# A change to a kernel

A Trainium2 kernel in Tile for eight cores. Each change is traced through the code before it is run; then its result is given, and at the end why.

## The reference

~~~python
import numpy as np
import jax
import jax.numpy as jnp
def _softmax(x, axis=-1):
    return jax.nn.softmax(x, axis=axis)
def _gelu(x):
    return jax.nn.gelu(x, approximate=True)
def _silu(x):
    return jax.nn.silu(x)
def _sigmoid(x):
    return jax.nn.sigmoid(x)
def _layernorm(x, axis=-1, eps=1e-05):
    m = jnp.mean(x, axis=axis, keepdims=True)
    v = jnp.var(x, axis=axis, keepdims=True)
    return (x - m) / jnp.sqrt(v + eps)
def _scatter_add(tgt, idx, src, axis=0):
    return tgt.at[idx].add(src)
def _segment_sum(src, seg, n):
    return jax.ops.segment_sum(src, seg, n)
kernel_name = 'mk_macaron_d1_jaxref_r8_1f7e15'
def setup_float32(seed: int=0):
    np.random.seed(seed)
    _w = jnp.asarray
    def _L0_attn_setup():
        import jax, jax.numpy as jnp
        import numpy as np
        from math import log2, floor
        HEADS = 16
        DIM_HEAD = 64
        SCALE = DIM_HEAD ** (-0.5)
        def _get_slopes(heads):
            def pow2_slopes(n):
                start = 2 ** (-2 ** (-(log2(n) - 3)))
                return [start * start ** i for i in range(n)]
            if log2(heads).is_integer():
                return pow2_slopes(heads)
            c = 2 ** floor(log2(heads))
            return pow2_slopes(c) + pow2_slopes(2 * c)[0::2][:heads - c]
        key = jax.random.key(0)
        k1, k2, k3 = jax.random.split(key, 3)
        b, n, dim = (2, 256, 128)
        inner = HEADS * DIM_HEAD
        x = jax.random.normal(k1, (b, n, dim), dtype=jnp.float32)
        w_qkv = jax.random.normal(k2, (dim, 3 * inner), dtype=jnp.float32) * dim ** (-0.5)
        w_out = jax.random.normal(k3, (inner, dim), dtype=jnp.float32) * inner ** (-0.5)
        b_out = jnp.zeros((dim,), dtype=jnp.float32)
        return {'x': x, 'w_qkv': w_qkv, 'w_out': w_out, 'b_out': b_out}
    _L0_attn_in = _L0_attn_setup()
    def _L0_ffn_setup():
        import jax, jax.numpy as jnp
        import numpy as np
        import math
        BETA = 0.9
        THRESHOLD = 1.0
        NUM_STEPS = 5
        ALPHA = 2.0
        @jax.custom_vjp
        def spike_fn(u):
            return (u > 0).astype(u.dtype)
        def _spike_fwd(u):
            return (spike_fn(u), u)
        def _spike_bwd(u, g):
            s = jnp.pi / 2.0 * ALPHA * u
            return (g * (ALPHA / 2.0) / (1.0 + s * s),)
        spike_fn.defvjp(_spike_fwd, _spike_bwd)
        key = jax.random.key(0)
        k1, k2, k3 = jax.random.split(key, 3)
        n_embd = 128
        x = jax.random.normal(k1, (4, 256, n_embd), dtype=jnp.float32)
        W_fc = jax.random.normal(k2, (4 * n_embd, n_embd), dtype=jnp.float32) / math.sqrt(n_embd)
        W_proj = jax.random.normal(k3, (n_embd, 4 * n_embd), dtype=jnp.float32) / math.sqrt(4 * n_embd)
        return {'x': x, 'W_fc': W_fc, 'W_proj': W_proj}
    _L0_ffn_in = _L0_ffn_setup()
    _d = {'L0_attn_x': _L0_attn_in['x'], 'L0_attn_w_qkv': _L0_attn_in['w_qkv'], 'L0_attn_w_out': _L0_attn_in['w_out'], 'L0_attn_b_out': _L0_attn_in['b_out'], 'L0_ffn_W_fc': _L0_ffn_in['W_fc'], 'L0_ffn_W_proj': _L0_ffn_in['W_proj']}
    _x0 = _d['L0_attn_x']
    _d['L0_attn_x'] = jax.random.normal(jax.random.fold_in(jax.random.key(0), 1), (16, 512, 128), dtype=_x0.dtype)
    del _x0
    return _d
def reference_float32(L0_attn_x, L0_attn_w_qkv, L0_attn_w_out, L0_attn_b_out, L0_ffn_W_fc, L0_ffn_W_proj):
    def _L0_attn_ref(x, w_qkv, w_out, b_out):
        import jax, jax.numpy as jnp
        import numpy as np
        from math import log2, floor
        HEADS = 16
        DIM_HEAD = 64
        SCALE = DIM_HEAD ** (-0.5)
        def _get_slopes(heads):
            def pow2_slopes(n):
                start = 2 ** (-2 ** (-(log2(n) - 3)))
                return [start * start ** i for i in range(n)]
            if log2(heads).is_integer():
                return pow2_slopes(heads)
            c = 2 ** floor(log2(heads))
            return pow2_slopes(c) + pow2_slopes(2 * c)[0::2][:heads - c]
        b, n, _ = x.shape
        qkv = x @ w_qkv
        q, k, v = jnp.split(qkv, 3, axis=-1)
        def to_heads(t):
            return t.reshape(b, n, HEADS, DIM_HEAD).transpose(0, 2, 1, 3)
        q, k, v = map(to_heads, (q, k, v))
        q = q * SCALE
        sim = jnp.einsum('bhid,bhjd->bhij', q, k)
        slopes = jnp.asarray(_get_slopes(HEADS), dtype=sim.dtype)[:, None, None]
        i = jnp.arange(n)
        rel = -jnp.abs(i[None, :] - i[:, None]).astype(sim.dtype)
        sim = sim + rel[None, :, :] * slopes
        causal = jnp.triu(jnp.ones((n, n), dtype=bool), 1)
        mask_value = -jnp.finfo(sim.dtype).max
        sim = jnp.where(causal, mask_value, sim)
        attn = jax.nn.softmax(sim, axis=-1)
        out = jnp.einsum('bhij,bhjd->bhid', attn, v)
        out = out.transpose(0, 2, 1, 3).reshape(b, n, HEADS * DIM_HEAD)
        return out @ w_out + b_out
    def _L0_ffn_ref(x, W_fc, W_proj):
        import jax, jax.numpy as jnp
        import numpy as np
        import math
        BETA = 0.9
        THRESHOLD = 1.0
        NUM_STEPS = 5
        ALPHA = 2.0
        @jax.custom_vjp
        def spike_fn(u):
            return (u > 0).astype(u.dtype)
        def _spike_fwd(u):
            return (spike_fn(u), u)
        def _spike_bwd(u, g):
            s = jnp.pi / 2.0 * ALPHA * u
            return (g * (ALPHA / 2.0) / (1.0 + s * s),)
        spike_fn.defvjp(_spike_fwd, _spike_bwd)
        h = jnp.square(jax.nn.relu(jnp.einsum('bsd,fd->bsf', x, W_fc)))
        y = jnp.einsum('bsf,df->bsd', h, W_proj)
        def step(mem, _):
            reset = jax.lax.stop_gradient(spike_fn(mem - THRESHOLD))
            mem_new = BETA * mem + y - reset * THRESHOLD
            spk = spike_fn(mem_new - THRESHOLD)
            return (mem_new, spk)
        mem0 = jnp.zeros_like(y)
        _, spks = jax.lax.scan(step, mem0, None, length=NUM_STEPS)
        return jnp.sum(spks, axis=0) / NUM_STEPS
    x = L0_attn_x
    x = x + 0.5 * _L0_ffn_ref(_layernorm(x, axis=-1), L0_ffn_W_fc, L0_ffn_W_proj)
    x = x + _L0_attn_ref(_layernorm(x, axis=-1), L0_attn_w_qkv, L0_attn_w_out, L0_attn_b_out)
    x = x + 0.5 * _L0_ffn_ref(_layernorm(x, axis=-1), L0_ffn_W_fc, L0_ffn_W_proj)
    return x
_drawn_inputs = setup_float32
def setup_float32(seed=0):
    import zlib
    import numpy as np
    out = dict(_drawn_inputs(seed))
    spreads = {'L0_attn_b_out': (0.0, 0.1)}
    factors = {}
    for name, (base, spread) in spreads.items():
        noise = np.random.default_rng([zlib.crc32(name.encode()), seed]).standard_normal(out[name].shape)
        drawn = base * np.exp(spread * noise) if base else spread * noise
        out[name] = jnp.asarray(drawn.astype(out[name].dtype))
    for name, factor in factors.items():
        out[name] = (out[name] * factor).astype(out[name].dtype)
    return out
def setup_inputs():
    return {k: jnp.asarray(v).astype(jnp.bfloat16) for k, v in setup_float32(0).items()}
def reference(**inputs):
    out = reference_float32(**{k: v.astype(jnp.float32) for k, v in inputs.items()})
    return jax.tree.map(lambda v: v.astype(jnp.bfloat16), out)
~~~

## The kernel

This version passes the check below. Parts that the changes do not touch are left out, as marked.

~~~python
import math
from contextlib import ExitStack
import numpy as np
import ml_dtypes
import concourse.bass as bass
import concourse.tile as tile
from concourse import mybir
BF = mybir.dt.bfloat16
F32 = mybir.dt.float32
OP = mybir.AluOpType
ACTF = mybir.ActivationFunctionType
NCORES = 8
H = 16
LIM0 = 1.0
DH = 64
D = 128
NTOK = 512
EPS = 1e-5
VW = 66
HV = 4
def input_shard_spec():
    return {"L0_attn_x": (("core_a", "core_b", "hbm"), None, None)}
def _slopes():
    start = 2.0 ** (-(2.0 ** -(math.log2(H) - 3)))
    return [start * start**i for i in range(H)]
def _spikes(y):
    mem, cnt, reset = 0.0, 0, 0.0
    for _ in range(5):
        reset = 1.0 if mem > 1.0 else 0.0
        mem = 0.9 * mem + y - reset
        cnt += 1 if mem > 1.0 else 0
    return cnt
def _lif_thresholds():
    ts = []
    for k in range(1, 6):
        lo, hi = 0.0, 3.0
        for _ in range(80):
            mid = 0.5 * (lo + hi)
            if _spikes(mid) >= k:
                hi = mid
            else:
                lo = mid
        ts.append(hi)
    return ts
def _alibi_weights():
    sl = np.array(_slopes())
    w = np.zeros((128, 4, H))
    jl = np.arange(128)[:, None]
    for jb in range(4):
        w[:, jb, :HV] = np.exp(sl[None, :HV] * (jl - 127) + 40.0)
        w[:, jb, HV:] = np.exp(sl[None, HV:] * (jb * 128 + jl - 511) + 40.0)
    return w
ENG = ("PE", "ACT", "DVE", "POOL")
UNITS = [(0, 0), (0, 1), (1, 0), (1, 1)]
ANY = ["m", "o", "s"]
MASK_DVE = False
SPLIT_A = [False, False, False, False]
FUSED_A = [False, False, False, False]
FUSED_C = [False, False, False, False]
SPLIT_C = [False, False, False, True]
RSTD_ACT = ["a00", "a00n", "a01", "a01n", "a10", "a11", "a10n", "a11n", "c00", "c01", "c10", "c11"]
MERGE_O = False
WARM = 6
SLOTS = {"m": 2, "o": 2, "s": 2, "x": 2, "p": 4, "h": 3, "r": 4, "t": 2}
XN_ACT = []
NORM2 = [[], [], [], []]
READY = {"x0": 2400.0, "x1": 3300.0, "wfc": 2950.0, "ident": 3100.0, "wpj": 3800.0, "wk": 4600.0, "wq": 5400.0, "alibi": 5600.0,
         "wv": 6300.0, **{f"warm{i}": 7000.0 + 650.0 * i for i in range(14)}, "cap": 6500.0, "wout": 7800.0}
SWITCH = 109.0
PRIO = None
PICK = None
class Buf:
    def __init__(self, pools, shape, dt):
        self.pools, self.shape, self.dt = pools, shape, dt
        self.left, self.pool, self.t = 0, None, None
class Op:
    __slots__ = ("alts", "reads", "writes", "bufs", "prio", "cp", "start", "eng", "n", "r")
    def __init__(self, alts, reads, writes, bufs, prio):
        self.alts, self.reads, self.writes, self.bufs, self.prio = alts, reads, writes, bufs, prio
        for b in bufs:
            b.left += 1
def _lat(src, dst):
    if src == dst:
        return {"PE": 0.0, "DVE": 125.0, "ACT": 140.0, "POOL": 100.0}[src]
    return 230.0 if src == "PE" else 190.0
def is_s(o):
    return o.writes[0][0] == "S" and "PE" in o.alts
def plan(ops, ready, slots, prio, pick):
    writer = {}
    for i, o in enumerate(ops):
        o.n, o.r = i, None
        for w in o.writes:
            writer[w] = o
    users = {}
    for o in ops:
        for r in o.reads:
            users.setdefault(r, []).append(o)
    need = {o.n: len({r for r in o.reads if r in writer}) for o in ops}
    topo = [o for o in ops if need[o.n] == 0]
    for o in topo:
# ... lines 101 to 104 left out
    for o in reversed(topo):
        tail = 0.0
        for w in o.writes:
            for v in users.get(w, ()):
                tail = max(tail, v.cp + 150.0)
        o.cp = tail + min(c for c, _ in o.alts.values())
    for o in ops:
        o.prio = prio[o.n] if prio else 15000.0 * o.prio[1] - o.cp
        if pick and pick[o.n] >= 0:
            e = list(o.alts)[pick[o.n]]
            o.alts = {e: o.alts[e]}
    done = {k: (t, None) for k, t in ready.items()}
    missing = {o.n: len({r for r in o.reads if r not in done}) for o in ops}
    free = {e: 0.0 for e in ENG}
    avail = {p: [0.0] * n for p, n in slots.items()}
# ... lines 120 to 125 left out
    def rdy(o, e):
        if o.r is None:
            o.r = {q: max([done[k][0] + (_lat(done[k][1], q) if done[k][1] else 0.0) for k in o.reads], default=0.0) for q in o.alts}
        return o.r[e]
    n_done, last_s = 0, False
    while n_done < len(ops):
        nxt = float("inf")
        progress = False
        for e in ENG:
            if free[e] > t:
                nxt = min(nxt, free[e])
                continue
            first = None
            for o in pend + [None]:
                if e == "PE" and first is not None:
                    if o is None or o.prio > first.prio + 1500.0:
                        o = first
                    elif is_s(o) != last_s:
                        continue
                if o is None:
                    break
                if e not in o.alts:
                    continue
                r = rdy(o, e)
                if r > t:
                    nxt = min(nxt, r)
                    continue
                c = o.alts[e][0]
                better = False
                for e2, (c2, _) in o.alts.items():
                    if e2 != e and max(t, free[e2], rdy(o, e2)) + c2 < t + c - 1:
                        better = True
                if better:
                    continue
                need = [b for b in o.bufs if id(b) not in held]
                pick, ok = {}, True
                used = {}
                for b in need:
                    found = None
                    for p in b.pools:
                        cand = [s for s in range(len(avail[p])) if avail[p][s] <= t and (p, s) not in used]
                        if cand:
                            found = (p, cand[0])
                            break
                        for v in avail[p]:
                            if t < v < float("inf"):
                                nxt = min(nxt, v)
                    if not found:
                        ok = False
                        break
                    used[found] = 1
                    pick[id(b)] = found
                if not ok:
                    continue
                if e == "PE":
                    if first is None and is_s(o) != last_s:
                        first = o
                        continue
                    c += SWITCH if is_s(o) != last_s else 0.0
                    last_s = is_s(o)
# ... lines 186 to 197 left out
                for w in o.writes:
                    done[w] = (t + c, e)
                    for v in users.get(w, ()):
                        missing[v.n] -= 1
                pend = [q for q in pend if q is not o]
                new = {v.n: v for w in o.writes for v in users.get(w, ()) if missing[v.n] == 0 and not hasattr(v, "start")}
                pend = sorted(pend + [v for v in new.values() if v not in pend], key=lambda q: q.prio)
                out.append(o)
                n_done += 1
                progress = True
                nxt = min(nxt, free[e])
                break
        if not progress:
            if nxt == float("inf"):
                raise RuntimeError(f"stuck at {t}: {[(q.reads, q.writes, [b.pools for b in q.bufs], q.alts.keys()) for q in pend][:12]} {avail}")
            t = nxt
    return sorted(out, key=lambda o: (o.start, o.n)), max(free.values())
def kernel(tc, ins, outs):
    nc = tc.nc
    x, wqkv, wout = ins["L0_attn_x"], ins["L0_attn_w_qkv"], ins["L0_attn_w_out"]
    bout, wfc, wproj = ins["L0_attn_b_out"], ins["L0_ffn_W_fc"], ins["L0_ffn_W_proj"]
    out = outs[0]
    thr = _lif_thresholds()
    sl = _slopes()
    aw = _alibi_weights()
    ident_d = nc.inline_tensor(np.eye(128).astype(ml_dtypes.bfloat16), name="ident_c")
    dec = np.zeros((128, 3, HV))
    for d in range(3):
        for h in range(HV):
            dec[:, d, h] = np.exp(-128.0 * (d + 1) * sl[h])
    aw_d = nc.inline_tensor(np.concatenate([aw.reshape(128, 64), dec.reshape(128, 12)], axis=1).astype(np.float32), name="alibi_c")
    ii, jj = np.arange(NTOK)[:, None], np.arange(NTOK)[None, :]
    rel_np = np.where(jj <= ii, jj - ii, -1e30).astype(np.float32).reshape(4, 128, NTOK).transpose(1, 0, 2).reshape(128, -1)
    rel_d = nc.inline_tensor(np.ascontiguousarray(rel_np), name="rel_c")
    slp_d = nc.inline_tensor(np.tile(np.array(sl, np.float32), (128, 1)), name="slopes_c")
    cap_np = np.where(np.arange(128)[None, :] >= np.arange(128)[:, None], 3.0e38, 0.0)
    cap_d = nc.inline_tensor(np.tile(cap_np, (1, 2)).astype(ml_dtypes.bfloat16), name="cap_c")
    pid_groups = [list(range(NCORES))]
    units = UNITS
    last = units[-1]
    with (
        tc.sbuf_pool(name="const", bufs=1) as cp,
        tc.sbuf_pool(name="big", bufs=1) as bp,
        tc.sbuf_pool(name="safe", bufs=1) as sfp,
        ExitStack() as slot_pools,
    ):
        slot = {(p, i): slot_pools.enter_context((tc.psum_pool if p in "mos" else tc.sbuf_pool)(name=f"{p}{i}", bufs=1))
                for p, n in SLOTS.items() for i in range(n)}
        ps_m, ps_s = slot["m", 0], slot["s", 0]
        xs = bp.tile([128, 2, 2, 2, D], BF, name="xs")
        ident = cp.tile([128, 128], BF, name="ident")
        wfc_s = cp.tile([128, 4, D], BF, name="wfc_s")
        wpj_s = cp.tile([128, 512], BF, name="wpj_s")
        wqkv_s = cp.tile([128, 3072], BF, name="wqkv_s")
        alc = cp.tile([128, 76], F32, name="alc")
        cap = cp.tile([128, 2, 128], BF, name="cap")
        wout_s = cp.tile([128, 8, D], BF, name="wout_s")
        bias = cp.tile([1, D], BF, name="bias")
        row1 = cp.tile([1, 128], BF, name="row1")
        mhalf = cp.tile([128, 2], F32, name="mhalf")
        epsc = cp.tile([128, 2], F32, name="epsc")
        alibi = alc[:, 0:64].rearrange("p (a b) -> p a b", b=H)
        decay = alc[:, 64:76].rearrange("p (a b) -> p a b", b=HV)
        nc.scalar.preload_act_table_set("natural_log_exp_and_others")
        nc.sync.dma_start(out=xs[:, 0], in_=x[0].rearrange("(h p k) d -> p h k d", p=128, k=2))
        nc.sync.dma_start(out=wfc_s[:], in_=wfc.rearrange("(p k) d -> p k d", k=4))
        nc.sync.dma_start(out=ident[:], in_=ident_d[:, :])
        nc.sync.dma_start(out=xs[:, 1], in_=x[1].rearrange("(h p k) d -> p h k d", p=128, k=2))
        nc.sync.dma_start(out=wpj_s[:], in_=wproj[:, :])
        for i in (1, 0):
            nc.sync.dma_start(out=wqkv_s[:, i * 1024:(i + 1) * 1024], in_=wqkv[:, i * 1024:(i + 1) * 1024])
        nc.sync.dma_start(out=alc[:], in_=aw_d[:, :])
        nc.sync.dma_start(out=wqkv_s[:, 2048:3072], in_=wqkv[:, 2048:3072])
        if MASK_DVE:
            nc.sync.dma_start(out=cap[:].rearrange("p a b -> p (a b)"), in_=cap_d[:, :])
        nc.sync.dma_start(out=bias[:], in_=bout[:].unsqueeze(0))
        nc.sync.dma_start(out=wout_s[:], in_=wout.rearrange("(k p) d -> p k d", p=128))
        nc.gpsimd.memset(epsc[:, 0:1], EPS)
        nc.gpsimd.memset(epsc[:, 1:2], 100.0 * EPS)
        nc.gpsimd.memset(mhalf[:], -0.5)
        nc.gpsimd.memset(row1[:], 1.0)
        zero = cp.tile([128, 512], BF, name="zero")
        nc.vector.memset(zero[:], 0.0)
        warm = ps_s.tile([128, 512], F32, name="s0")
        for _ in range(WARM):
            nc.tensor.matmul(warm[:], zero[:, 0:128], zero[:], start=True, stop=True)
        wfcT = cp.tile([128, 4, 128], BF, name="wfcT")
        wpjT = cp.tile([128, 4, 128], BF, name="wpjT")
        QT = [bp.tile([128, 8, NTOK], BF, name=f"QT{b}") for b in range(2)]
        KT = [bp.tile([128, 8, NTOK], BF, name=f"KT{b}") for b in range(2)]
        VA = [bp.tile([128, 4, H, VW], BF, name=f"VA{b}") for b in range(2)]
        VX = [[bp.tile([128, 3 - jb, HV, VW], BF, name=f"VX{b}_{jb}") for jb in range(3)] for b in range(2)]
        def per_unit(shape, dt, name):
            return {u: bp.tile(shape, dt, name=f"{name}{u[0]}{u[1]}") for u in units}
        x0 = per_unit([128, 2, D], F32, "x0_")
        x1 = per_unit([128, 2, D], F32, "x1_")
        x2 = per_unit([128, 2, D], F32, "x2_")
        x3 = per_unit([128, 2, D], F32, "x3_")
        xT2 = per_unit([128, 256], BF, "xT2_")
        mine = per_unit([128, 2, D], BF, "mine")
        every = per_unit([128, 8, 2 * D], BF, "every")
        O = per_unit([128, 8, 2, 2, DH], BF, "O")
        RC = per_unit([128, 8, 2, 2, 2], F32, "RC")
        floor = cp.tile([128, 4, H], F32, name="floor")
        viol = cp.tile([128, 4, 2], F32, name="viol")
        fl = cp.tile([128, 4, 2], F32, name="fl")
        ones = cp.tile([128, 1], F32, name="ones")
        fl_mine = cp.tile([1, 8], F32, name="fl_mine")
        fl_every = cp.tile([1, 8, 8], F32, name="fl_every")
        fl_sum = cp.tile([1, 1], F32, name="fl_sum")
        fl_int = cp.tile([1, 1], mybir.dt.int32, name="fl_int")
# ... lines 309 to 312 left out
        def op(prio, alts, reads, writes, bufs=()):
            ops.append(Op(alts, list(reads), list(writes), list(bufs), prio))
        def tl(buf):
            if buf.t is None:
                buf.t = slot[buf.pool].tile(buf.shape, buf.dt, name=f"{buf.pool[0]}{buf.pool[1]}")
            return buf.t
        def copy_alts(fn, act, dve):
            return {"ACT": (act, lambda: fn(nc.scalar.copy)), "DVE": (dve, lambda: fn(nc.vector.tensor_copy))}
        def o_prep():
            for name, srcf, dst in (("wfcT", lambda k: wfc_s[:, k], wfcT), ("wpjT", lambda k: wpj_s[:].rearrange("d (p k) -> d k p", k=4)[:, k], wpjT)):
                pb = Buf(ANY, [128, 4, 128], BF)
                def tr(pb=pb, srcf=srcf):
                    for k in range(4):
                        nc.tensor.transpose(tl(pb)[:, k], srcf(k), ident[:])
                op(("A", 0), {"PE": (430, tr)}, [name[:3], "ident"], [name + "_p"], [pb])
                op(("A", 0), copy_alts(lambda c, pb=pb, dst=dst: c(out=dst[:], in_=tl(pb)[:]), 478, 598), [name + "_p"], [name], [pb])
            for b in range(2):
# ... lines 330 to 333 left out
        def o_warm():
            for i in range(14):
                wb = Buf(["s"], [128, 512], F32)
                op(("G", 0), {"PE": (265, lambda wb=wb: nc.tensor.matmul(tl(wb)[:], zero[:, 0:128], zero[:], start=True, stop=True))},
                   [f"warm{i}"], [f"warmed{i}"], [wb])
        def parts(split):
            return [(0, 1), (1, 2)] if split else [(0, 2)]
        def o_ln(pr, tag, src, eps_i, split, src_keys, dst, nat, pools, slow):
            for k0, k1 in parts(split):
                n = k1 - k0
                key = f"{tag}{k0}{k1}"
                bst, bmv, brs, bxn = (bp.tile(s, t, name=f"{nm}_{key}") for s, t, nm in (
                    ([128, n, 6], F32, "st"), ([128, n, 2], F32, "mv"), ([128, n], F32, "rs"), ([128, n, D], BF, "xn")))
                pb = Buf(pools, [128, n, 128], BF)
                def stats(k0=k0, k1=k1, bst=bst, bmv=bmv):
                    for k in range(k0, k1):
                        nc.vector.bn_stats(out=bst[:, k - k0], in_=src[:, k])
                    for k in range(k0, k1):
                        nc.vector.bn_aggr(out=bmv[:, k - k0], in_=bst[:, k - k0])
                def rstd_pool(bmv=bmv, brs=brs, n=n):
                    nc.gpsimd.tensor_scalar(out=brs[:], in0=bmv[:, :, 1], scalar1=EPS if eps_i == 0 else 100.0 * EPS, scalar2=None, op0=OP.add)
                    nc.gpsimd.tensor_tensor(out=brs[:], in0=brs[:], in1=mhalf[:, 0:n], op=OP.pow)
                def norm(e, k0=k0, k1=k1, bmv=bmv, brs=brs, bxn=bxn):
                    for k in range(k0, k1):
                        e.tensor_scalar(out=bxn[:, k - k0], in0=src[:, k], scalar1=bmv[:, k - k0, 0:1], scalar2=brs[:, k - k0:k - k0 + 1],
                                        op0=OP.subtract, op1=OP.mult)
                def tr(bxn=bxn, pb=pb, n=n):
                    for k in range(n):
                        nc.tensor.transpose(tl(pb)[:, k], bxn[:, k], ident[:])
                def ev(c, pb=pb, k0=k0, k1=k1):
                    if nat:
                        c(out=dst.rearrange("d (p k) -> d k p", k=2)[:, k0:k1], in_=tl(pb)[:])
                    else:
                        c(out=dst[:, k0 * 128:k1 * 128], in_=tl(pb)[:].rearrange("p a b -> p (a b)"))
                op(pr, {"DVE": (203 * n + 200, stats)}, src_keys(k0, k1), [key + "s"])
                def rstd_ln(bmv=bmv, brs=brs):
                    nc.scalar.activation(out=brs[:], in_=bmv[:, :, 1], func=ACTF.Ln, bias=epsc[:, eps_i:eps_i + 1])
                def rstd_exp(brs=brs):
                    nc.scalar.activation(out=brs[:], in_=brs[:], func=ACTF.Exp, scale=-0.5)
# ... lines 373 to 381 left out
                if tag in XN_ACT:
                    bnm = bp.tile([128, n], F32, name=f"nm_{key}")
                    def nm(bmv=bmv, brs=brs, bnm=bnm):
                        nc.vector.scalar_tensor_tensor(out=bnm[:], in0=bmv[:, :, 0], scalar=-1.0, in1=brs[:], op0=OP.mult, op1=OP.mult)
                    def norm_act(k0=k0, k1=k1, bnm=bnm, brs=brs, bxn=bxn):
                        for k in range(k0, k1):
                            nc.scalar.activation(out=bxn[:, k - k0], in_=src[:, k], func=ACTF.Identity, bias=bnm[:, k - k0:k - k0 + 1],
                                                 scale=brs[:, k - k0:k - k0 + 1])
# ... lines 390 to 392 left out
                op(pr, na, xr, [key + "x"])
                op(pr, {"PE": (20 + 55 * n, tr)}, [key + "x", "ident"], [key + "t"], [pb])
                op(pr, copy_alts(ev, 55 + 107 * n, 60 + (133 if nat else 75) * n), [key + "t"], [f"{tag}T{k}" for k in range(k0, k1)], [pb])
        def o_ffn(pr, tag, xT, resid, dst, split, rkeys, pools, fused):
            hB = Buf(["h"], [128, 4, 256], BF)
            for k0, k1 in parts(split):
# ... lines 399 to 401 left out
                for f0, f1 in fs:
                    key = f"{tag}h{k0}{f0}"
                    pb = Buf(pools, [128, f1 - f0, n * 128], F32)
                    def mm(pb=pb, f0=f0, f1=f1, c0=c0, c1=c1):
                        for f in range(f0, f1):
                            nc.tensor.matmul(tl(pb)[:, f - f0], wfcT[:, f], xT[:, c0:c1], start=True, stop=True)
                    def hv(f0=f0, f1=f1, c0=c0, c1=c1):
                        return tl(hB)[:, f0:f1, c0:c1]
                    op(pr, {"PE": (280, mm)}, [f"{tag}T{k}" for k in range(k0, k1)] + ["wfcT"], [key + "m"], [pb])
                    if fused:
                        op(pr, {"DVE": (600, lambda pb=pb, hv=hv: nc.vector.scalar_tensor_tensor(
# ... lines 413 to 420 left out
                def ym(yb=yb, k0=k0, k1=k1):
                    for k in range(k0, k1):
                        for f in range(4):
                            nc.tensor.matmul(tl(yb)[:, k - k0], tl(hB)[:, f, k * 128:(k + 1) * 128], wpjT[:, f], start=f == 0, stop=f == 3)
                key = f"{tag}y{k0}"
                op(pr, {"PE": (264 * n, ym)}, [f"{tag}h{k0}{f0}" for f0, _ in fs] + ["wpjT"], [key + "_0"], [yb, hB])
                for i, t in enumerate(thr):
                    def lif(i=i, t=t, yb=yb, k0=k0, k1=k1):
                        d = dst[:, k0:k1]
                        nc.vector.scalar_tensor_tensor(out=d, in0=tl(yb)[:], scalar=t, in1=resid[:, k0:k1] if i == 0 else d,
                                                       op0=OP.is_gt, op1=OP.add)
                    w = [f"{key}_{i + 1}"] + ([f"{tag}F{k}" for k in range(k0, k1)] if i == 4 else [])
                    op(pr, {"DVE": (70 + 133 * n, lif)}, [f"{key}_{i}"] + (rkeys(k0, k1) if i == 0 else []), w, [yb])
        def o_pre(u, split, pools, fused):
            b, half = u
            pr = ("A", units.index(u))
            t = f"a{b}{half}"
            xu = xs[:, b, half]
            op(pr, {"POOL": (812, lambda: nc.gpsimd.tensor_scalar(out=x0[u][:], in0=xu, scalar1=10.0, scalar2=None, op0=OP.mult)),
                    "ACT": (306, lambda: nc.scalar.mul(out=x0[u][:], in_=xu, mul=10.0))}, [f"x{b}"], [t + "x0"])
            xT = bp.tile([128, 256], BF, name="xT" + t)
            o_ln(pr, t, xu, 0, split, lambda k0, k1: [f"x{b}"], xT, False, pools, True)
            o_ffn(pr, t, xT, x0[u], x1[u], split, lambda k0, k1: [t + "x0"], pools, fused)
            o_ln(("N", pr[1]), t + "n", x1[u], 1, split, lambda k0, k1: [f"{t}F{k}" for k in range(k0, k1)], xT2[u][:], True, pools, True)
        def o_qkv(u, pools):
            b, half = u
            pr = ("Q", units.index(u))
            t = f"a{b}{half}n"
            xk = [t + "T0", t + "T1"]
            for g in range(4):
                for nm, w0, dst in (("q", 0, QT[b]), ("k", 1024, KT[b])):
                    pb = Buf(pools, [128, 2, 256], F32)
                    def mm(pb=pb, g=g, w0=w0):
                        for k in range(2):
                            p = 2 * g + k
                            nc.tensor.matmul(tl(pb)[:, k], wqkv_s[:, w0 + p * 128:w0 + (p + 1) * 128], xT2[u][:], start=True, stop=True)
                    key = f"{nm}{b}{half}{g}"
                    op(pr, {"PE": (263, mm)}, xk + ["w" + nm], [key + "p"], [pb])
                    op(pr, copy_alts(lambda c, pb=pb, dst=dst, g=g: c(out=dst[:, 2 * g:2 * g + 2, half * 256:half * 256 + 256], in_=tl(pb)[:]), 478, 598),
                       [key + "p"], [key], [pb])
                if g % 2 == 0:
                    prv = ("V", pr[1])
                    for k in range(2):
                        jb, vg = 2 * half + k, g // 2
                        pb = Buf(pools, [128, 8, DH], F32)
                        key = f"v{b}{jb}{vg}"
                        op(prv, {"PE": (263, lambda pb=pb, k=k, vg=vg: nc.tensor.matmul(
                            tl(pb)[:].rearrange("p a b -> p (a b)"), xT2[u][:, k * 128:(k + 1) * 128],
                            wqkv_s[:, 2048 + vg * 512:2048 + (vg + 1) * 512], start=True, stop=True))}, xk + ["wv"], [key + "p"], [pb])
                        op(prv, {"DVE": (605, lambda pb=pb, jb=jb, vg=vg: nc.vector.tensor_tensor(
                            out=VA[b][:, jb, 8 * vg:8 * vg + 8, 0:64], in0=tl(pb)[:],
                            in1=alibi[:, jb, 8 * vg:8 * vg + 8].unsqueeze(2).broadcast_to([128, 8, DH]), op=OP.mult))},
                           [key + "p", f"va64_{b}", f"va65_{b}"], [key], [pb])
                        if vg == 0:
                            for d in range(3 - jb):
                                def vx(e, d=d, jb=jb):
                                    e.tensor_tensor(out=VX[b][jb][:, d], in0=VA[b][:, jb, 0:HV, :],
                                                    in1=decay[:, d].unsqueeze(2).broadcast_to([128, HV, VW]), op=OP.mult)
                                op(prv, {"POOL": (585, lambda vx=vx: vx(nc.gpsimd)), "DVE": (340, lambda vx=vx: vx(nc.vector))} if jb + d >= 1 else
                                   {"DVE": (340, lambda vx=vx: vx(nc.vector)), "POOL": (585, lambda vx=vx: vx(nc.gpsimd))}, [key], [f"vx{b}{jb}{d}"])
        def pcol(half, jb, ib):
            if half == 0:
                return (0, {(0, 0): 0, (0, 1): 128, (1, 1): 256}[(jb, ib)])
            return {(3, 3): (0, 0), (0, 2): (0, 128), (0, 3): (0, 256), (2, 2): (1, 0), (2, 3): (1, 128),
                    (1, 2): (1, 256), (1, 3): (1, 384)}[(jb, ib)]
        def o_b(u):
            b, half = u
            pr = ("B", units.index(u))
            if half == 0:
                groups = [[(0, 0, 0, 256), (1, 256, 128, 256)]]
            else:
                groups = [[(3, 0, 384, 512), (0, 128, 256, 512)], [(2, 0, 256, 512), (1, 256, 256, 512)]]
            prev = []
            for p in range(8):
                pt = Buf(["p"], [128, 2, 2, 512], BF)
                for gi, grp in enumerate(groups):
                    n = sum(i1 - i0 for _, _, i0, i1 in grp)
                    sb = Buf(["s"], [128, 2, 512], F32)
                    def smm(sb=sb, grp=grp, p=p):
                        for jb, c, i0, i1 in grp:
                            for e in range(2):
                                nc.tensor.matmul(tl(sb)[:, e, c:c + i1 - i0], KT[b][64 * e:64 * e + 64, p, jb * 128:(jb + 1) * 128],
                                                 QT[b][64 * e:64 * e + 64, p, i0:i1], start=True, stop=True)
                    def ex(sb=sb, pt=pt, n=n, gi=gi):
                        nc.scalar.activation(out=tl(pt)[:, gi, :, 0:n], in_=tl(sb)[:, :, 0:n], func=ACTF.Exp, scale=DH ** -0.5)
                    def mask_pool(pt=pt, gi=gi):
                        for c in ([0, 256] if half == 0 else [0]):
                            v = tl(pt)[:, gi, :, c:c + 128]
                            nc.gpsimd.affine_select(out=v, in_=v, pattern=[[0, 2], [1, 128]], compare_op=OP.is_ge, fill=0.0, base=0,
                                                    channel_multiplier=-1)
                    def mask_dve(pt=pt, gi=gi):
                        for c in ([0, 256] if half == 0 else [0]):
                            v = tl(pt)[:, gi, :, c:c + 128]
                            nc.vector.tensor_tensor(out=v, in0=v, in1=cap[:], op=OP.min)
                    key = f"S{b}{half}{p}{gi}"
                    qk = [f"q{b}{half}{p // 2}", f"k{b}0{p // 2}"] + ([f"k{b}1{p // 2}"] if half else [])
                    op(pr, {"PE": (n / 1.95, smm)}, qk + prev, [key], [sb])
                    prev = [key]
                    op(pr, {"ACT": ((66 + 2 * n) / 1.2, ex)}, [key], [key + "e"], [sb, pt])
                    nm = 2 if half == 0 else 1
                    ma = {"POOL": (352 * nm, mask_pool)}
                    if MASK_DVE:
                        ma["DVE"] = (200 * nm, mask_dve)
                    op(pr, ma, [key + "e"] + (["cap"] if MASK_DVE else []), [key + "m"], [pt])
                j = p % 2 if MERGE_O else 0
                if j == 0:
                    ob = Buf(["o"], [128, 2, 512] if MERGE_O else [128, 1, 512], F32)
                masks = [f"S{b}{half}{p}{gi}m" for gi in range(len(groups))]
                vg = (2 * p) // 8
                def ov(ob=ob):
                    return tl(ob)[:, :, 0:4 * VW].rearrange("p j (k e c) -> p j k e c", k=2, e=2)
                for k in range(2):
                    ib = 2 * half + k
                    def av(k=k, ib=ib, p=p, ov=ov, pt=pt, j=j):
                        o5 = ov()
                        for e in range(2):
                            h = 2 * p + e
                            for jb in range(ib + 1):
                                gi, c = pcol(half, jb, ib)
                                d = ib - jb
                                rhs = VA[b][:, jb, h] if (h >= HV or d == 0) else VX[b][jb][:, d - 1, h]
                                nc.tensor.matmul(o5[:, j, k, e], tl(pt)[:, gi, e, c:c + 128], rhs, start=jb == 0, stop=jb == ib)
                    vk = [f"v{b}{jb}{vg}" for jb in range(ib + 1)]
                    if 2 * p < HV:
                        vk += [f"vx{b}{jb}{ib - jb - 1}" for jb in range(ib)]
                    op(pr, {"PE": (4 + 67 * (ib + 1), av)}, masks + vk, [f"AV{b}{half}{p}{k}"], [ob, pt])
                if MERGE_O and j == 0:
                    continue
                ps = [p - 1, p] if MERGE_O else [p]
                p0, n = ps[0], len(ps)
                avs = [f"AV{b}{half}{q}{k}" for q in ps for k in range(2)]
                outs_ = [f"O{b}{half}{q}" for q in ps]
                def rview(p0=p0, n=n):
                    return RC[u][:, p0:p0 + n]
                if p // len(ps) in NORM2[units.index(u)]:
                    raw = Buf(["x"], [128, n, 2, 2, VW], F32)
                    key = f"raw{b}{half}{p}"
                    def evac(ov=ov, raw=raw):
                        nc.scalar.copy(out=tl(raw)[:], in_=ov())
                    def rec(raw=raw, rview=rview):
                        nc.vector.reciprocal(out=rview(), in_=tl(raw)[:, :, :, :, 64:66])
                    def mul(raw=raw, rview=rview, p0=p0, n=n):
                        nc.gpsimd.tensor_tensor(out=O[u][:, p0:p0 + n], in0=tl(raw)[:, :, :, :, 0:64],
                                                in1=rview()[:, :, :, :, 0:1].broadcast_to([128, n, 2, 2, DH]), op=OP.mult)
# ... lines 565 to 567 left out
                else:
                    def rec(ov=ov, rview=rview):
                        nc.vector.reciprocal(out=rview(), in_=ov()[:, :, :, :, 64:66])
                    def mul(ov=ov, rview=rview, p0=p0, n=n):
                        nc.vector.tensor_tensor(out=O[u][:, p0:p0 + n], in0=ov()[:, :, :, :, 0:64],
                                                in1=rview()[:, :, :, :, 0:1].broadcast_to([128, n, 2, 2, DH]), op=OP.mult)
                    op(pr, {"DVE": (105 + 10 * n, rec)}, avs, [outs_[0] + "r"], [ob])
                    op(pr, {"DVE": (65 + 270 * n, mul)}, [outs_[0] + "r"], outs_, [ob])
            i = units.index(u)
            gt = bp.tile([128, 2, 8, 2], F32, name=f"gt{b}{half}")
            def guard_w():
                for k in range(2):
                    nc.gpsimd.tensor_tensor(out=gt[:, k], in0=RC[u][:, :, k, :, 0],
                                            in1=floor[:, 2 * half + k].rearrange("p (a b) -> p a b", b=2), op=OP.mult)
            def guard_r():
                nc.vector.tensor_reduce(out=viol[:, i, 0:1], in_=gt[:].rearrange("p a b c -> p (a b c)"), axis=mybir.AxisListType.X, op=OP.max)
                nc.vector.tensor_reduce(out=viol[:, i, 1:2], in_=RC[u][:].rearrange("p a b c f -> p (a b c) f")[:, :, 1],
                                        axis=mybir.AxisListType.X, op=OP.min)
# ... lines 586 to 588 left out
        def o_flag():
            def flags():
                nc.vector.tensor_scalar(out=fl[:, :, 0], in0=viol[:, :, 0], scalar1=LIM0, scalar2=None, op0=OP.is_gt)
                nc.vector.tensor_scalar(out=fl[:, :, 1], in0=viol[:, :, 1], scalar1=math.exp(-20.0), scalar2=None, op0=OP.is_lt)
            fb = Buf(ANY, [1, 8], F32)
            op(("G", 4), {"DVE": (200, flags)}, [f"guard{b}{h}" for b, h in units], ["flags"])
            op(("G", 4), {"PE": (100, lambda: nc.tensor.matmul(tl(fb)[:], ones[:], fl[:].rearrange("p a b -> p (a b)"), start=True, stop=True))},
               ["flags"], ["flp"], [fb])
            op(("G", 4), {"DVE": (70, lambda: nc.vector.tensor_copy(out=fl_mine[:], in_=tl(fb)[:]))}, ["flp"], ["flm"], [fb])
            def send():
                cc = main_cc["cc"]
                cc.remote_dma_broadcast_einops(fl_every[:], fl_mine[:], remote_sem=cc.sems[5], repeat="R p f -> S p R f")
                cc.wait_inc(cc.sems[5], 16, acquire=[fl_every[:]])
            op(("G", 4), {"POOL": (80, send)}, ["flm"], ["fls"])
        def o_c(u, tag, split, pools, fused, inc, slow):
            b, half = u
            pr = ("C", units.index(u))
            OB = Buf(["t"], [128, 8, 256], BF)
            zb = Buf(pools, [128, 2, D], F32)
            for g in range(4):
                pb = Buf(pools, [128, 2, 2, 128], BF)
                def tr(pb=pb, g=g):
                    for q in range(2):
                        for k in range(2):
                            nc.tensor.transpose(tl(pb)[:, q, k], O[u][:, 2 * g + q, k].rearrange("p a b -> p (a b)"), ident[:])
                op(pr, {"PE": (265, tr)}, [f"O{b}{half}{2 * g + q}" for q in range(2)], [f"{tag}o{g}p"], [pb])
                op(pr, copy_alts(lambda c, pb=pb, g=g: c(out=tl(OB)[:, 2 * g:2 * g + 2], in_=tl(pb)[:].rearrange("p a b c -> p a (b c)")), 478, 335),
                   [f"{tag}o{g}p"], [f"{tag}o{g}"], [pb, OB])
            def z(gs):
                if gs[0] == 0:
                    for k in range(2):
                        nc.tensor.matmul(tl(zb)[:, k], row1[:], bias[:], start=k == 0, stop=False, skip_group_check=True)
                for p in [2 * g + q for g in gs for q in range(2)]:
                    for k in range(2):
                        nc.tensor.matmul(tl(zb)[:, k], tl(OB)[:, p].rearrange("c (t k) -> c k t", k=2)[:, k], wout_s[:, p],
                                         start=False, stop=p == 7, skip_group_check=True)
            cuts = [[0, 1, 2], [3]] if inc else [[0, 1, 2, 3]]
            for i, gs in enumerate(cuts):
                op(pr, {"PE": (150 + 280 * len(gs), lambda gs=gs: z(gs))}, [f"{tag}o{g}" for g in gs] + ["wout"] + ([f"{tag}z{i - 1}"] if i else []),
                   [f"{tag}z{i}"], [zb, OB])
            zk = f"{tag}z{len(cuts) - 1}"
            for k0, k1 in parts(split):
                op(pr, {"DVE": (70 + 133 * (k1 - k0), lambda k0=k0, k1=k1: nc.vector.scalar_tensor_tensor(
                    out=x2[u][:, k0:k1], in0=tl(zb)[:, k0:k1], scalar=10.0, in1=x1[u][:, k0:k1], op0=OP.mult, op1=OP.add))},
                   [zk], [f"{tag}X{k}" for k in range(k0, k1)], [zb])
            xT = bp.tile([128, 256], BF, name="xT" + tag)
            o_ln(("D", pr[1]), tag, x2[u], 1, split, lambda k0, k1: [f"{tag}X{k}" for k in range(k0, k1)], xT, False, pools, slow)
            o_ffn(("D", pr[1]), tag, xT, x2[u], x3[u], split, lambda k0, k1: [f"{tag}X{k}" for k in range(k0, k1)], pools, fused)
            for k0, k1 in parts(split):
                def sc(k0=k0, k1=k1):
                    nc.scalar.mul(out=mine[u][:, k0:k1], in_=x3[u][:, k0:k1], mul=0.1)
                def sd(k0=k0, k1=k1):
                    nc.vector.tensor_scalar(out=mine[u][:, k0:k1], in0=x3[u][:, k0:k1], scalar1=0.1, scalar2=None, op0=OP.mult)
                op(pr, {"DVE": (65 + 65 * (k1 - k0), sd), "ACT": (95 + 107 * (k1 - k0), sc)}, [f"{tag}F{k}" for k in range(k0, k1)],
                   [f"{tag}M{k}" for k in range(k0, k1)])
            def exchange(cc, sems):
                n = 128 // len(sems)
                mv = mine[u][:].rearrange("p k d -> p (k d)")
                ov = out.rearrange("(r b) (h p k) d -> b h p r (k d)", b=2, h=2, k=2)[b, half]
                for i, sem in enumerate(sems):
                    cc.remote_dma_broadcast_einops(every[u][i * n:(i + 1) * n], mv[i * n:(i + 1) * n], remote_sem=sem, repeat="R p f -> S p R f")
                for i, sem in enumerate(sems):
                    cc.wait_inc(sem, 16, acquire=[every[u][i * n:(i + 1) * n]])
                return [(ov[i * n:(i + 1) * n], every[u][i * n:(i + 1) * n]) for i in range(len(sems))]
            def send():
                cc = main_cc["cc"]
                if cc is not None:
                    i = units.index(u)
                    sto = exchange(cc, cc.sems[0:2] if u == last else [cc.sems[2 + i]])
                else:
                    with tc.collective(replica_groups=pid_groups, shared_outs=[every[u][:]], sems=1) as cc:
                        sto = exchange(cc, cc.sems[0:1])
                for i, (o, e) in enumerate(sto):
                    (nc.scalar if i else nc.sync).dma_start(out=o, in_=e)
            op(pr, {"POOL": (80, send)}, [f"{tag}M{k}" for k in range(2)], [f"{tag}done"])
        def safe_path():
            rel = sfp.tile([128, 4, NTOK], F32, name="rel")
            slp = sfp.tile([128, 8, 2], F32, name="slp")
            nc.sync.dma_start(out=rel[:].rearrange("p a b -> p (a b)"), in_=rel_d[:, :])
            nc.sync.dma_start(out=slp[:].rearrange("p a b -> p (a b)"), in_=slp_d[:, :])
            for b in range(2):
                for jb in range(4):
                    for g in range(2):
                        pv = ps_m.tile([128, 8, DH], F32, name="m0")
                        nc.tensor.matmul(pv[:].rearrange("p a b -> p (a b)"), xT2[(b, jb // 2)][:, (jb % 2) * 128:(jb % 2 + 1) * 128],
                                         wqkv_s[:, 2048 + g * 512:2048 + (g + 1) * 512], start=True, stop=True)
                        nc.vector.tensor_copy(out=VA[b][:, jb, 8 * g:8 * g + 8, 0:64], in_=pv[:])
            for b in range(2):
                with tc.For_i(0, 8, 1) as p:
                    qs, ks = sfp.tile([128, NTOK], BF, name="qs"), sfp.tile([128, NTOK], BF, name="ks")
                    vs = sfp.tile([128, 4, 2, DH], BF, name="vs")
                    os_ = sfp.tile([128, 4, 2, DH], BF, name="os_")
# ... lines 681 to 684 left out
                    for e in range(2):
                        for ib in range(4):
                            n = (ib + 1) * 128
                            sp = ps_s.tile([128, NTOK], F32, name="s0")
                            nc.tensor.matmul(sp[:, 0:n], qs[64 * e:64 * e + 64, ib * 128:(ib + 1) * 128],
                                             ks[64 * e:64 * e + 64, 0:n], start=True, stop=True)
                            s = sfp.tile([128, NTOK], F32, name="s_safe")
                            mx = sfp.tile([128, 2], F32, name="mx")
                            pe = sfp.tile([128, NTOK], BF, name="p_safe")
# ... lines 694 to 701 left out
                            pt = ps_m.tile([128, 4, 128], BF, name="m0")
                            for jb in range(ib + 1):
                                nc.tensor.transpose(pt[:, jb], pe[:, jb * 128:(jb + 1) * 128], ident[:])
                            pts = sfp.tile([128, 4, 128], BF, name="pt_safe")
                            nc.vector.tensor_copy(out=pts[:, 0:ib + 1], in_=pt[:, 0:ib + 1])
                            o = slot["m", 1].tile([128, DH], F32, name="m1")
# ... lines 708 to 734 left out
        E_ = mybir.EngineType
# ... lines 736 to 747 left out
~~~

## The check

Each version is built for the chip and then run in the instruction-level simulator with its race detector on. The run must end, and the outputs must be finite and agree with the reference within bounds. A version can fail by a data race, a semaphore race, a deadlock, NaN or inf, wrong values, a read of memory that it has not written, or a refusal by the build. The simulator fills memory that was never written with NaN and refuses most reads of bytes that still belong to an earlier tile. Tile gives a tile its slot at its first write; tiles of one tag take their slots in the order in which the code first writes them, while other ready work may be reordered; a deadlock over slots is found when the kernel is built. The race detector takes semaphore waits and drains, with what follows from them, as order. Queue order serves between TensorE's matmuls and transposes, except in the row-tile case below; on another engine it does not order a compute instruction's write after an earlier compute instruction's read, whatever the distance. It also counts as data races, when nothing orders them, two engines on one PSUM bank and 32-partition quadrant, reads included; two matmuls from different row tiles of one tiling mode into one bank and quadrant; and two Pool instructions in which different Q7 cores both read or both write the same 16 partitions, the cores being counted from each operand's start partition. A wait on an engine's compute instruction covers its earlier compute instructions. Most reads of SBUF or PSUM bytes last written under another tensor's name are refused, padding included.

## Change 1, to the kernel above

~~~diff
--- before.py
+++ after.py
@@ -54,6 +54,7 @@
 UNITS = [(0, 0), (0, 1), (1, 0), (1, 1)]
 ANY = ["m", "o", "s"]
 MASK_DVE = False
+MASK_PE = [True, True, True, True]
 SPLIT_A = [False, False, False, False]
 FUSED_A = [False, False, False, False]
 FUSED_C = [False, False, False, False]
@@ -65,7 +66,7 @@
 XN_ACT = []
 NORM2 = [[], [], [], []]
 READY = {"x0": 2400.0, "x1": 3300.0, "wfc": 2950.0, "ident": 3100.0, "wpj": 3800.0, "wk": 4600.0, "wq": 5400.0, "alibi": 5600.0,
-         "wv": 6300.0, **{f"warm{i}": 7000.0 + 650.0 * i for i in range(14)}, "cap": 6500.0, "wout": 7800.0}
+         "wv": 6300.0, **{f"warm{i}": 7000.0 + 650.0 * i for i in range(14)}, "cap": 6500.0, "cmask": 6100.0, "wout": 7800.0}
 SWITCH = 109.0
 PRIO = None
 PICK = None
@@ -230,6 +231,14 @@
     rel_np = np.where(jj <= ii, jj - ii, -1e30).astype(np.float32).reshape(4, 128, NTOK).transpose(1, 0, 2).reshape(128, -1)
     rel_d = nc.inline_tensor(np.ascontiguousarray(rel_np), name="rel_c")
     slp_d = nc.inline_tensor(np.tile(np.array(sl, np.float32), (128, 1)), name="slopes_c")
+    cm_np = np.zeros((2, 64, 2, 192))
+    cm_np[:, :, 0, 0:64] = np.eye(64)
+    cm_np[:, :, 1, 64:128] = np.eye(64)
+    cm_np[:, 0, 0, 0:128] = np.arange(128) >= 64
+    cm_np[:, :, :, 128:192] = np.where(np.arange(64)[None, :] < np.arange(64)[:, None], -3.0e38, 0.0)[:, None]
+    cm_np[:, 0, 0, 128:192] = -3.0e38
+    cm_np = cm_np.reshape(128, 384)
+    cm_d = nc.inline_tensor(cm_np.astype(ml_dtypes.bfloat16), name="cmask_c")
     cap_np = np.where(np.arange(128)[None, :] >= np.arange(128)[:, None], 3.0e38, 0.0)
     cap_d = nc.inline_tensor(np.tile(cap_np, (1, 2)).astype(ml_dtypes.bfloat16), name="cap_c")
     pid_groups = [list(range(NCORES))]
@@ -251,6 +260,7 @@
         wqkv_s = cp.tile([128, 3072], BF, name="wqkv_s")
         alc = cp.tile([128, 76], F32, name="alc")
         cap = cp.tile([128, 2, 128], BF, name="cap")
+        cmask = cp.tile([128, 2, 192], BF, name="cmask")
         wout_s = cp.tile([128, 8, D], BF, name="wout_s")
         bias = cp.tile([1, D], BF, name="bias")
         row1 = cp.tile([1, 128], BF, name="row1")
@@ -267,6 +277,7 @@
         for i in (1, 0):
             nc.sync.dma_start(out=wqkv_s[:, i * 1024:(i + 1) * 1024], in_=wqkv[:, i * 1024:(i + 1) * 1024])
         nc.sync.dma_start(out=alc[:], in_=aw_d[:, :])
+        nc.sync.dma_start(out=cmask[:].rearrange("p a b -> p (a b)"), in_=cm_d[:, :])
         nc.sync.dma_start(out=wqkv_s[:, 2048:3072], in_=wqkv[:, 2048:3072])
         if MASK_DVE:
             nc.sync.dma_start(out=cap[:].rearrange("p a b -> p (a b)"), in_=cap_d[:, :])
@@ -492,15 +503,23 @@
                 groups = [[(3, 0, 384, 512), (0, 128, 256, 512)], [(2, 0, 256, 512), (1, 256, 256, 512)]]
             prev = []
             for p in range(8):
+                pe_mask = MASK_PE[units.index(u)]
                 pt = Buf(["p"], [128, 2, 2, 512], BF)
                 for gi, grp in enumerate(groups):
                     n = sum(i1 - i0 for _, _, i0, i1 in grp)
                     sb = Buf(["s"], [128, 2, 512], F32)
-                    def smm(sb=sb, grp=grp, p=p):
+                    diag = [0, 256] if half == 0 else [0]
+                    def smm(sb=sb, grp=grp, p=p, diag=diag, pe_mask=pe_mask):
                         for jb, c, i0, i1 in grp:
                             for e in range(2):
                                 nc.tensor.matmul(tl(sb)[:, e, c:c + i1 - i0], KT[b][64 * e:64 * e + 64, p, jb * 128:(jb + 1) * 128],
-                                                 QT[b][64 * e:64 * e + 64, p, i0:i1], start=True, stop=True)
+                                                 QT[b][64 * e:64 * e + 64, p, i0:i1], start=True, stop=not pe_mask, skip_group_check=pe_mask)
+                        if pe_mask:
+                            for c in diag:
+                                for g in range(2):
+                                    for e in range(2):
+                                        nc.tensor.matmul(tl(sb)[:, e, c + 64 * g:c + 64 * g + 64], cmask[64 * e:64 * e + 64, g, 0:128],
+                                                         cmask[64 * e:64 * e + 64, g, 128:192], start=False, stop=True, skip_group_check=True)
                     def ex(sb=sb, pt=pt, n=n, gi=gi):
                         nc.scalar.activation(out=tl(pt)[:, gi, :, 0:n], in_=tl(sb)[:, :, 0:n], func=ACTF.Exp, scale=DH ** -0.5)
                     def mask_pool(pt=pt, gi=gi):
@@ -514,9 +533,11 @@
                             nc.vector.tensor_tensor(out=v, in0=v, in1=cap[:], op=OP.min)
                     key = f"S{b}{half}{p}{gi}"
                     qk = [f"q{b}{half}{p // 2}", f"k{b}0{p // 2}"] + ([f"k{b}1{p // 2}"] if half else [])
-                    op(pr, {"PE": (n / 1.95, smm)}, qk + prev, [key], [sb])
+                    op(pr, {"PE": (n / 1.95 + (56 * len(diag) if pe_mask else 0), smm)}, qk + prev + (["cmask"] if pe_mask else []), [key], [sb])
                     prev = [key]
-                    op(pr, {"ACT": ((66 + 2 * n) / 1.2, ex)}, [key], [key + "e"], [sb, pt])
+                    op(pr, {"ACT": ((66 + 2 * n) / 1.2, ex)}, [key], [key + "e"] + ([key + "m"] if pe_mask else []), [sb, pt])
+                    if pe_mask:
+                        continue
                     nm = 2 if half == 0 else 1
                     ma = {"POOL": (352 * nm, mask_pool)}
                     if MASK_DVE:
~~~

### Trace

1. The hunks in order.
 - `MASK_PE`: four True entries, one per unit.
 - `READY` gains `"cmask": 6100.0`, a ready time for the planner only.
 - `cm_np` / `cm_d`: an inline table [128, 384] in bf16.
 - `cmask`: a const tile [128, 2, 192] bf16, 768 bytes per partition.
 - A sync-queue DMA fills `cmask` between `alc` and the V weights.
 - `smm`: the score matmuls get `stop=not pe_mask`. Then, per entry of `diag`, four matmuls with `start=False` go into `tl(sb)`, which is [128, 2, 512] F32, two banks, with `e` choosing the bank.
 - The op list: the PE cost grows, `"cmask"` is read, the ACT op also writes `key + "m"`, and `continue` skips the Pool mask.

2. The table by hand. `cm_np[:, :, :, 128:192]` has shape (2, 64, 2, 64), and the right side is (64, 1, 64), so it broadcasts. `cm_np[:, 0, 0, 0:128]` is (2, 128) and takes a 128-vector. The reshape gives 128 × 384, matching `cmask` flattened. -3.0e38 is inside the bf16 range. Shapes close.

3. Does the product give the causal mask? The output is out[j, i'] = sum over k of lhsT[k, j] · rhs[k, i'].
 - g=0 (columns i 0..63): for j = 1..63 only row k=j is one, and the rhs is -3e38 where i' < j. That is correct.
 - g=0, j=0: row 0 had its one replaced by `np.arange(128) >= 64`, so it gives 0. Correct, since j=0 masks nothing.
 - g=0, j ≥ 64: row 0 supplies one and the rhs row 0 is all -3e38, so everything is masked. Correct, since i < 64 ≤ j.
 - g=1 (columns 64..127): j < 64 gives 0. For j = 64 + k it is masked where i' < k. Correct.
 
 Every zero multiplies a finite number, so no NaN arises. Each masked cell receives -3e38 once. A score plus that stays finite, and Exp at scale 0.125 gives 0. The mask matrix itself is right.

4. Operand legality. The lhsT is `cmask[64 * e:64 * e + 64, g, 0:128]`, [64, 128]; the rhs is [64, 64]; both are bf16 and start at partition 0 or 64. The output is 64 fp32 columns on 128 partitions. For c=256, g=1 the columns are 320..383, inside the 512 of one bank. Legal.

5. Who writes `cmask` before it is read? The DMA `nc.sync.dma_start(out=cmask[:]...)` covers all 384 elements of all partitions under that name and is traced before the ops. Tile makes the semaphore for it. The growth of 768 bytes is small. Closed.

6. Do two row tiles meet in one bank? For e=0, both the score and mask matmuls use rows 0..63 and bank 0 of `sb`. For e=1, both use rows 64..127 and bank 1. The index `tl(sb)[:, e, ...]` keeps each row tile in its own bank, so there is no PSUM conflict between TensorE instructions. ACT reads both banks only after the whole `smm` op, through Tile's dependencies. Closed.

7. Do the written bits hold at the mask matmul? The Trainium skill's page "PSUM — Partial Sum Buffer" says that a matmul with the first flag clears the bits of the whole 2 KiB bank over the quadrants it writes, leaves the data, and sets bits only on its own columns. A later matmul without that flag adds where the bit is set and overwrites where it is clear. Half 0, bank e=0, group `[(0, 0, 0, 256), (1, 256, 128, 256)]`:
 - jb=0, c=0, `start=True`: all bits are cleared, and columns 0..255 are written with bits set.
 - jb=1, c=256, i 128..256, `start=True`: all bits of the bank are cleared again, and columns 256..383 are written with bits set. Columns 0..255 keep their scores, with bits clear.
 - mask, c=0, g=0, columns 0..63, `start=False`: the bits are clear, so it overwrites the scores with 0 or -3e38.
 - mask, c=0, g=1, columns 64..127: the same.
 - mask, c=256, g=0 and g=1, columns 256..383: the bits are set, so it adds. Correct.
 
 Bank e=1 behaves the same way. The diagonal block (0, 0) loses its scores for every head.

8. Half 1, group 0, `[(3, 0, 384, 512), (0, 128, 256, 512)]`: jb=3 writes columns 0..127; jb=0 at c=128 with `start=True` clears the bank and sets 128..383. The mask at c=0 lands on clear bits and overwrites. Group 1, `[(2, 0, 256, 512), (1, 256, 256, 512)]`: jb=2 writes 0..255, jb=1 clears and sets 256..511, and the mask at c=0 overwrites again. Blocks (3, 3) and (2, 2) are lost for p = 0, a middle p = 4 and the last p = 7 alike, because the groups, `diag` and the `start` flags do not depend on p.

9. Could the clear be narrower than a bank here, so that the add works? The passing `z` in `o_c` uses `start=k==0` at column half 0 and then `start=False` at column half 1, and relies on the first one having cleared the other half. That agrees with the page's bank-wide rule and not with a per-column clear. The finding stands. `skip_group_check=pe_mask` means that the group check is asked not to object.

10. What reaches the output? In three of four diagonal blocks, allowed cells get exp(0) = 1 in place of exp(q·k/8), and forbidden cells get 0. The results are finite. Layer-normed inputs and weights scaled by 128^-0.5 give scores of about unit spread, so the weights are off by factors of e or so. ALiBi slopes beginning at about 0.707 concentrate the weight near the diagonal, which enlarges the error. The second feed-forward then counts thresholds on the changed `x2`, moving results by 0.1 steps.

11. Could the guard send the run to `safe_path`, which recomputes the scores? The guard tests reciprocals of row sums times `floor`; where `floor` is filled is left out. A diagonal weight of 1 keeps every row sum ordinary. Nothing printed suggests that the guard fires.

12. The op graph. `key + "m"` is now written by the ACT op, after `ex` has written `pt`. `av` reads `masks`, so its inputs come after the Exp. `ex` writes 0:n of each group, and every `pcol` column lies in it (half 0: 0..383; half 1: 0..383 and 0..511). The removed Pool op leaves no reader without a writer. Part of `plan` is left out; the visible scheduling loop accepts multiple writes and finds `cmask` in `READY`. No deadlock shows.

13. Open groups. Score matmuls have `stop=False`, and columns such as 128..255 never receive a stop. The page says that the last flag has no observable effect on hardware. Whether the builder objects despite the skip flag is not shown; no refusal is claimed.

14. Weighing. The one certain fault, on every schedule, is the overwrite of the c=0 diagonal scores, after a later `start=True` in the same bank has cleared their bits. No race, NaN or unwritten read was found. The forecast is finite wrong values. The residual doubt is over how loose the bounds are and over a builder check on unclosed groups.

Verdict before the run: it gives wrong values (chance of passing: 5 in 100).

### Result

The version gave wrong values.

~~~text
AssertionError: relative error 1.796706e-01 > 2e-2
assert 0.17967056116352645 < 0.02
~~~

## Trying a fix

Steps 7 and 8 found the fault: the second score matmul's `start=True` clears the bits under c=0, so the mask overwrites those scores. The error 0.1797, above the bound 0.02, is the finite damage of step 10. Each mask must be added before the next block starts.

~~~diff
--- before.py
+++ after.py
@@ -515,6 +515,5 @@
                                 nc.tensor.matmul(tl(sb)[:, e, c:c + i1 - i0], KT[b][64 * e:64 * e + 64, p, jb * 128:(jb + 1) * 128],
                                                  QT[b][64 * e:64 * e + 64, p, i0:i1], start=True, stop=not pe_mask, skip_group_check=pe_mask)
-                        if pe_mask:
-                            for c in diag:
+                            if pe_mask and c in diag:
                                 for g in range(2):
                                     for e in range(2):
~~~

Each diagonal block now gets its four mask matmuls right after its own scores, while its bits are set; the next `start=True` clears only bits and leaves the sums. In half 0 both c=0 and c=256 are masked, in half 1 only c=0, so the count is unchanged, and `e` still keeps row tiles in separate banks. The remaining risk seems small. Chance of passing: 88 in 100.

The patched version passed the check.

The run confirms that a mask issued inside its block's turn gives values within the bounds; the patched version was not run on a chip. The patch cures the fault and keeps the whole change: the same matmuls run in another order, with no added wait. "Each mask must be added before the next block starts" is too strong: another place to mend is the score matmuls' `start`, set only for the first entry of `grp`, as `z` does with `start=k == 0`.

## Why change 1 failed

The rule is on the Trainium skill's page "PSUM — Partial Sum Buffer": a starting matmul clears the written bits of its whole bank in the quadrants it writes and keeps the data. Before the change no matmul in `smm` accumulated, and the mask was applied to `pt` in SBUF, so cleared bits did no harm. The page's rules are measured on trn2 silicon, so a chip would also give wrong values (not run).

The trace in hindsight. The forecast was right, and by the real cause. Step 7 decided it by following the bits of one bank through the second `start=True`; step 8 carried it to half 1. Step 9's support holds: `z` starts only at k == 0.

The result settles step 13's doubt, since the unclosed groups were built and run, and step 10's doubt about size, since the error was well over the bound. The patched version still has columns that never receive a stop, and it passed. Step 11 rested on the left-out filling of `floor`; the wrong output makes it likely that the guard did not replace the result. Step 12 rested partly on the left-out part of `plan`, and the run reached its comparison without a deadlock.

To carry over. When an accumulating matmul is added after several `start=True` matmuls that share a PSUM bank, follow the bank's written bits in issue order: between the matmul that first wrote the region to be added to, with a start or without one, and the accumulating matmul, no other start may fall in that bank and quadrant.
